# A change to a kernel

A Trainium2 kernel in raw Bass. Each change is traced through the code before it is run; then its result is given, and at the end why.

## The kernel

This version passes the check below. Lines that stand in the diff are not repeated here, as marked.

~~~python
from contextlib import ExitStack
import numpy as np
import concourse.bass as bass
from concourse import mybir
ALU = mybir.AluOpType
ACT = mybir.ActivationFunctionType
AX_X = mybir.AxisListType.X
F32 = mybir.dt.float32
F32R = mybir.dt.float32r
U32 = mybir.dt.uint32
P = 128
F = 32
D = 64
O = 128
H = O // 2
TB = 8
N = TB * D
Q = 4
FQ = F // Q
# ... lines 20 to 36 stand in the diff
        for part in range(2):
            for m in range(FQ):
                row_f[q * 32 + part * FQ + m] = q * FQ + m
    sel0 = np.zeros((P, C0, P), np.float32)
    for k in range(C0):
        for g in range(4):
            for i in range(F):
                shift = 16 if k == 4 else 4 * k + g
                sel0[row_f == (i + shift) % F, k, g * F + i] = 1.0
    sel1 = np.zeros((P, C1 // Q, P), np.float32)
    for c in range(C1 // Q):
        for j in range(2):
            sel1[(row_f >= 0) & (row_f % FQ == 2 * c + j), c, j * H:(j + 1) * H] = 1.0
    both = np.concatenate([sel0, sel1, np.eye(P, dtype=np.float32)[:, None, :]], axis=1)
    return np.ascontiguousarray(both.reshape(P, -1))
def dlrm_tower(nc, dense, ids, tables, Wt1, bt1, Wt2, bt2, Wt3, W0, b0, W1, b1, consts, out):
    B, ND = dense.shape
    TILES = B // TB
    BG = B // P
# ... lines 56 to 79 stand in the diff
        def pb(name, shape):
            return ctx.enter_context(nc.psum_tensor(name, shape, F32))
# ... lines 82 to 90 stand in the diff
        w0s = sb("w0s", [P, 20, F])
        w_hi = sb("w_hi", [P, C0 + C1, P], F32R)
        w_lo = sb("w_lo", [P, C0 + C1, P], F32R)
        b0_sb = sb("b0_sb", [P, 1])
        b1_sb = sb("b1_sb", [P, 1])
# ... lines 96 to 108 stand in the diff
        zA = sb("zA", [P, B])
        zB = sb("zB", [P, B])
        wtA = sb("wtA", [P, M1])
        wtB = sb("wtB", [P, M1])
        wt2 = sb("wt2", [P, K1, M2])
# ... lines 114 to 137 stand in the diff
        dense_t_done = sem("dense_t_done")
        hid_done = sem("hid_done")
        zeroed = sem("zeroed")
        parts_zeroed = sem("parts_zeroed")
        sel_done = sem("sel_done")
        w0s_done = sem("w0s_done")
        w1s_done = sem("w1s_done")
        transposed = sem("transposed")
        w_hi_done = sem("w_hi_done")
        w_lo_done = sem("w_lo_done")
        rem_w_done = sem("rem_w_done")
        dense_done = sem("dense_done")
        x_in = [sem(f"x_in{k}") for k in range(NBUF)]
        spread_done = sem("spread_done")
        mult_done = sem("mult_done")
        hi_done = sem("hi_done")
        pool_lo_done = sem("pool_lo_done")
        dve_lo_done = sem("dve_lo_done")
        prod_done = sem("prod_done")
        out0_read = sem("out0_read")
        out1_read = sem("out1_read")
        sum0_done = sem("sum0_done")
        sum1_done = sem("sum1_done")
        m1_done = sem("m1_done")
        h1_done = sem("h1_done")
        m2_done = sem("m2_done")
        h2_done = sem("h2_done")
        m3_done = sem("m3_done")
# ... lines 166 to 181 stand in the diff
        block = ctx.enter_context(nc.Block())
        @block.sync
        def _(sp):
            sp.dma_start(idx[:, :, :], ids.rearrange("(g p) f -> p g f", p=P)).then_inc(idx_in, 16)
            sp.dma_start(const[:, :, :], consts.rearrange("p (n m) -> p n m", m=P)).then_inc(c_in, 16)
            sp.dma_start(w0, W0).then_inc(w_in, 16)
            sp.dma_start(w1, W1.rearrange("o (h m) -> o h m", m=F)).then_inc(w_in, 16)
            sp.dma_start(b0_sb[:, :], b0.rearrange("(o a) -> o a", a=1)).then_inc(m_in, 16)
            sp.dma_start(b1_sb[:, :], b1.rearrange("(o a) -> o a", a=1)).then_inc(m_in, 16)
            sp.dma_start(dense_sb[:, :, :], dense.rearrange("(g p) n -> p g n", p=P)).then_inc(m_in, 16)
            sp.wait_ge(zeroed, 2)
            sp.dma_start(wtA[0:ND, :], Wt1[3 * H:3 * H + ND, :]).then_inc(m_in, 16)
            sp.dma_start(wtA[H:P, :], Wt1[0:H, :]).then_inc(m_in, 16)
            sp.dma_start(wtB[:, :], Wt1[H:3 * H, :]).then_inc(m_in, 16)
            sp.dma_start(wt2[:, :, :], Wt2.rearrange("(k p) n -> p k n", p=P)).then_inc(m_in, 16)
# ... lines 197 to 234 stand in the diff
            sp.wait_ge(y_out, 16)
        @block.gpsimd
        def _(pool):
# ... lines 238 to 275 stand in the diff
                if model:
# ... lines 277 to 297 stand in the diff
                act.wait_ge(m1_done, k + 1)
                nc.scalar.activation(h1[:, k, :], mlp1(k), ACT.Relu, bias=bt1_sb[:, k:k + 1]).then_inc(h1_done, 1)
            for k in range(K2):
                act.wait_ge(m2_done, k + 1)
                nc.scalar.activation(h2[:, k, :], mlp2(k), ACT.Relu, bias=bt2_sb[:, k:k + 1]).then_inc(h2_done, 1)
            act.wait_ge(m3_done, 1)
            nc.scalar.activation(y[:, :], mlp3, ACT.Copy).then_inc(y_done, 1)
        @block.vector
        def _(dve):
            nc.vector.memset(parts[:, :, :].bitcast(F32), 0.0).then_inc(parts_zeroed, 1)
            dve.wait_ge(w_in, 32)
            step = F + 1
            def run(at, n):
                return w0[:, at:at + step * (n - 1) + 1:step]
            nc.vector.tensor_copy(w0s[:, 0, :], run(0, F))
            for s in range(1, F // 2):
                nc.vector.tensor_tensor(w0s[:, s, 0:F - s], run(s, F - s), run(F * s, F - s), ALU.add)
                nc.vector.tensor_tensor(w0s[:, s, F - s:F], run(F * (F - s), s), run(F - s, s), ALU.add)
            for r in range(4):
# ... lines 317 to 379 stand in the diff
        def _(pe):
# ... lines 381 to 394 stand in the diff
            last.then_inc(dense_t_done, 1)
            pe.wait_ge(sel_done, 1)
# ... lines 397 to 424 stand in the diff
                    if not (layer == 0 and c == C0 - 1):
# ... lines 426 to 441 stand in the diff
            for k in range(K1):
                nc.tensor.matmul(mlp1(k), wtA[:, k * P:(k + 1) * P], zA[:, :], start=True, stop=False)
                nc.tensor.matmul(mlp1(k), wtB[:, k * P:(k + 1) * P], zB[:, :], start=False, stop=True).then_inc(m1_done, 1)
            for j in range(K2):
                for k in range(K1):
                    pe.wait_ge(h1_done, k + 1)
                    last = nc.tensor.matmul(mlp2(j), wt2[:, k, j * P:(j + 1) * P], h1[:, k, :], start=(k == 0), stop=(k == K1 - 1))
                last.then_inc(m2_done, 1)
            for k in range(K2):
                pe.wait_ge(h2_done, k + 1)
                last = nc.tensor.matmul(mlp3, wt3[:, k:k + 1], h2[:, k, :], start=(k == 0), stop=(k == K2 - 1))
            last.then_inc(m3_done, 1)
_INS = (["dense_ctx", "ids"] + [f"tbl_{f}" for f in range(F)]
        + ["W_top1", "b_top1", "W_top2", "b_top2", "W_top3", "L0_rec_W0", "L0_rec_b0", "L0_rec_W1", "L0_rec_b1"])
def kernel(**inputs):
    import numpy as _np
    import concourse.bacc as _bacc
    from concourse import mybir as _mybir
    from concourse.bass_utils import run_bass_kernel_spmd as _run
    nc = _bacc.Bacc("TRN2", target_bir_lowering=False, num_devices=1)
    arrays, aps = {}, []
    for name in _INS:
        a = _np.ascontiguousarray(inputs[name])
        arrays[f"in_{name}"] = a
        aps.append(nc.dram_tensor(f"in_{name}", a.shape, _mybir.dt.from_np(a.dtype), kind="ExternalInput").ap())
    c = constants()
    arrays["in_constants"] = c
    c_ap = nc.dram_tensor("in_constants", c.shape, _mybir.dt.from_np(c.dtype), kind="ExternalInput").ap()
    out = nc.dram_tensor("out", (inputs["ids"].shape[0], 1), _mybir.dt.float32, kind="ExternalOutput").ap()
    dlrm_tower(nc, aps[0], aps[1], aps[2:2 + F], *aps[2 + F:], c_ap, out)
    r = _run(nc, [arrays], core_ids=[0])
    return r.results[0]["out"]
~~~

## The check

Each version is built for the chip and then run in the instruction-level simulator with its race detector on. The run must end, and the outputs must be finite and agree with the reference within bounds. A version can fail by a data race, a semaphore race, a deadlock, NaN or inf, wrong values, a read of memory that it has not written, or a refusal by the build. The simulator fills memory that was never written with NaN and refuses most reads of bytes that still belong to an earlier tile.

## Change 1, to the kernel above

~~~diff
--- before.py
+++ after.py
@@ -20,17 +20,24 @@
 C0 = 5
 C1 = H * F // P
 NBUF = 4
-ZBUF = 4
-LAG = 3
-GMAX = 3
+PAIR = 2
+RING = 6
+ZRING = 4
+LAG = 4
+AHEAD = 2
 ORDER1 = [(n % Q) * (C1 // Q) + n // Q for n in range(C1)]
-SLOTS = [(0, [0, 1, 2]), (0, [3, 4])]
-for a, b in ((0, 3), (3, 6), (6, 9), (9, 12), (12, 14), (14, 16)):
-    SLOTS.append((1, ORDER1[a:b]))
+PAIRS1 = [ORDER1[a:a + PAIR] for a in range(0, C1, PAIR)]
+SLOTS = [
+    (0, [0, 1], "pool"), (0, [2, 3], "vector"), (1, PAIRS1[0], "pool"), (0, [4], "vector"),
+    (1, PAIRS1[1], "pool"), (1, PAIRS1[2], "pool"), (1, PAIRS1[3], "vector"), (1, PAIRS1[4], "pool"),
+    (1, PAIRS1[5], "pool"), (1, PAIRS1[6], "vector"), (1, PAIRS1[7], "pool"),
+]
 S = len(SLOTS)
-POOL_SHARE = [2, 1, 2, 2, 2, 2, 1, 1]
+FIRST0, LAST0, FIRST1, LAST1 = 0, 3, 2, S - 1
+BANKS = [0, 1, 2, 0, 2, 1, 0, 1, 2, 1, 2]
+POOL_SLOTS = [s for s in range(S) if SLOTS[s][2] == "pool"]
 def slots_of(i, tiles):
-    return [s for s in range(S) if (s >= 2 or i < tiles) and (s < 2 or i > 0)]
+    return [s for s in range(S) if (i > 0 if SLOTS[s][0] else i < tiles)]
 def constants():
     row_f = np.full(P, -1)
     for q in range(Q):
@@ -56,24 +63,32 @@
     M1, M2 = Wt1.shape[1], Wt2.shape[1]
     K1, K2 = M1 // P, M2 // P
     NC = C0 + C1 // Q + 1
+    PIECES = BG * Q
     x_dram = nc.dram_tensor("x_dram", (F, B, D), F32).ap()
     parts_dram = nc.dram_tensor("parts_dram", (Q, 2, FQ, B, D), F32).ap()
-    def group(i, s):
-        if isinstance(i, int) and i == 0:
-            return s
-        if isinstance(i, int) and i == TILES:
-            return S * i - S + s
-        return S * i + (s + 2 - S)
-    def residue(model, s, n):
-        edge = model in (0, TILES)
-        return (s if edge else s + 2) % n
     everything = [(i, s) for i in range(TILES + 1) for s in slots_of(i, TILES)]
+    def number(i, model, s, which=("pool", "vector")):
+        chosen = [g for g in everything if SLOTS[g[1]][2] in which]
+        per = sum(x[2] in which for x in SLOTS)
+        at = chosen.index((model, s))
+        return at if isinstance(i, int) else i * per + (at - model * per)
     def before(i, model, s, lag):
         at = everything.index((model, s)) - lag
-        if at < 0:
-            return None
+        return at_group(i, model, at) if at >= 0 else None
+    def at_group(i, model, at):
         mi, ms = everything[at]
         return i + (mi - model) if mi != model else i, mi, ms
+    def last_user(i, model, s, buffer):
+        for at in range(everything.index((model, s)) - 1, -1, -1):
+            if buffer(everything[at][1]) == buffer(s):
+                return at_group(i, model, at)
+        return None
+    def bank(s):
+        return BANKS[s]
+    def part_buffer(s):
+        return s % RING
+    def z_buffer(s):
+        return POOL_SLOTS.index(s) % ZRING if s in POOL_SLOTS else None
     with ExitStack() as ctx:
         def sb(name, shape, dt=F32):
             return ctx.enter_context(nc.sbuf_tensor(name, shape, dt))
@@ -82,9 +97,11 @@
         def sem(name):
             return ctx.enter_context(nc.semaphore(name))
         idx = sb("idx", [P, BG, F], mybir.dt.int32)
-        emb = sb("emb", [P, BG, F, D])
-        emb_hi = sb("emb_hi", [P, F, D], F32R)
-        emb_lo = sb("emb_lo", [P, F, D], F32R)
+        idx_now = sb("idx_now", [P, FQ], mybir.dt.int32)
+        EMB = Q + AHEAD
+        emb = sb("emb", [P, EMB, FQ, D])
+        emb_hi = sb("emb_hi", [P, EMB, FQ, D], F32R)
+        emb_lo = sb("emb_lo", [P, EMB, FQ, D], F32R)
         const = sb("const", [P, NC, P])
         sel = sb("sel", [P, NC - 1, P], F32R)
         ident = const[:, NC - 1, :]
@@ -96,13 +113,13 @@
         x4 = sb("x4", [P, NBUF, N])
         parts = sb("parts", [P, NBUF, N], F32R)
         hid = sb("hid", [P, NBUF, N])
-        z = sb("z", [P, ZBUF, GMAX, N])
+        z = sb("z", [P, ZRING, PAIR, N])
+        z_hi = sb("z_hi", [P, RING, PAIR, N], F32R)
+        z_lo = sb("z_lo", [P, RING, PAIR, N], F32R)
         z_flat = z[:, :, :, :].rearrange("p b k n -> p (b k n)")
         w0 = z_flat[:, 0:F * F]
         w1 = z_flat[:, F * F:F * F + H * F].rearrange("p (h m) -> p h m", m=F)
-        w1s = z_flat[:, F * F + H * F:F * F + 2 * H * F].rearrange("p (m h) -> p m h", h=H)
-        z_hi = sb("z_hi", [P, ZBUF, GMAX, N], F32R)
-        z_lo = sb("z_lo", [P, ZBUF, GMAX, N], F32R)
+        w1s = hid[:, :, :].rearrange("p b n -> p (b n)").rearrange("p (m h) -> p m h", h=H)
         direct0 = sb("direct0", [P, N])
         direct1 = sb("direct1", [P, N])
         dense_sb = sb("dense_sb", [P, BG, ND])
@@ -114,24 +131,29 @@
         wt3 = sb("wt3", [P, K2])
         bt1_sb = sb("bt1_sb", [P, K1])
         bt2_sb = sb("bt2_sb", [P, K2])
-        h1 = emb[:, 0, :, :].rearrange("p f d -> p (f d)").rearrange("p (k b) -> p k b", k=K1)
-        h2 = emb[:, 1, 0:K2 * B // D, :].rearrange("p f d -> p (f d)").rearrange("p (k b) -> p k b", k=K2)
+        emb_flat = emb[:, :, :, :].rearrange("p e f d -> p (e f d)")
+        h1 = emb_flat[:, 0:K1 * B].rearrange("p (k b) -> p k b", k=K1)
+        h2 = emb_flat[:, K1 * B:(K1 + K2) * B].rearrange("p (k b) -> p k b", k=K2)
         y = sb("y", [1, B])
-        spread = [pb("spread0", [P, GMAX, N]), pb("spread1", [P, GMAX, N])]
+        spread = [pb(f"spread{k}", [P, PAIR, N]) for k in range(3)]
         out0 = pb("out0", [P, N])
         out1 = pb("out1", [P, N])
-        mlp3 = spread[1][0:1, 1, :]
+        mlp3 = spread[2][0:1, 0, :]
+        WGROUP = 3
+        WGROUPS = (C0 + C1) // WGROUP
+        def w_bank(g):
+            return spread[g % 3][:, 0, 0:WGROUP * P].rearrange("p (c n) -> p c n", n=P)
         def mlp1(k):
-            return spread[k // GMAX][:, k % GMAX, :]
+            return spread[k // PAIR][:, k % PAIR, :]
         def mlp2(k):
             return (out0, out1)[k][:, :]
         idx_in = sem("idx_in")
-        gathered = [sem(f"gathered{g}") for g in range(BG)]
+        gathered = [sem(f"gathered{p}") for p in range(EMB)]
         cut_hi = sem("cut_hi")
         cut_lo = sem("cut_lo")
-        stored_x = sem("stored_x")
-        stored_hi = sem("stored_hi")
-        stored_lo = sem("stored_lo")
+        stored = sem("stored")
+        idx_copied = sem("idx_copied")
+        loop_gathered = sem("loop_gathered")
         w_in = sem("w_in")
         c_in = sem("c_in")
         m_in = sem("m_in")
@@ -166,16 +188,22 @@
         y_done = sem("y_done")
         y_out = sem("y_out")
         LOADS = 16 * (Q + Q)
+        STORES = 16 * 3
         FIRST, LAST = 2, TILES - 2
-        assert (LAST - FIRST) % NBUF == 0
+        TURNS = (LAST - FIRST) // NBUF
+        BUSY = PIECES - EMB
+        assert (LAST - FIRST) % NBUF == 0 and BUSY % Q == Q - AHEAD and AHEAD == 2
         def iterations(eng, body):
             for i in range(FIRST):
-                body(i, i)
-            with eng.Fori(0, (LAST - FIRST) // NBUF) as turn:
+                body(i, i, None)
+            with eng.Fori(0, BUSY) as turn:
                 for r in range(NBUF):
-                    body(turn * NBUF + (FIRST + r), FIRST + NBUF + r)
+                    body(turn * NBUF + (FIRST + r), FIRST + NBUF + r, turn if r == NBUF - 1 else None)
+            with eng.Fori(BUSY, TURNS) as turn:
+                for r in range(NBUF):
+                    body(turn * NBUF + (FIRST + r), FIRST + NBUF + r, None)
             for i in range(LAST, TILES + 1):
-                body(i, i)
+                body(i, i, None)
         def landed(i, model):
             first = model % NBUF
             return (i - (first - NBUF)) * (LOADS // NBUF)
@@ -197,38 +225,48 @@
             sp.dma_start(wt3[:, :], Wt3.rearrange("(k p) n -> p (k n)", p=P), allow_slow_non_contiguous=True).then_inc(m_in, 16)
             sp.dma_start(bt1_sb[:, :], bt1.rearrange("(k p) -> p k", p=P), allow_slow_non_contiguous=True).then_inc(m_in, 16)
             sp.dma_start(bt2_sb[:, :], bt2.rearrange("(k p) -> p k", p=P), allow_slow_non_contiguous=True).then_inc(m_in, 16)
-            for g in range(BG):
-                rows = slice(g * P, (g + 1) * P)
-                sp.wait_ge(gathered[g], 16 * F)
-                sp.dma_start(x_dram[:, rows, :].rearrange("f b d -> b f d"), emb[:, g, :, :]).then_inc(stored_x, 16)
-                for part, (src, cut, stored) in enumerate(((emb_hi, cut_hi, stored_hi), (emb_lo, cut_lo, stored_lo))):
-                    sp.wait_ge(cut, g + 1)
-                    for q in range(Q):
-                        sp.dma_start(parts_dram[q, part, :, rows, :].rearrange("m b d -> b m d"),
-                                     src[:, q * FQ:(q + 1) * FQ, :].bitcast(F32)).then_inc(stored, 16)
-            sp.wait_ge(parts_zeroed, 1)
-            sp.wait_ge(stored_x, 16 * BG)
-            sp.wait_ge(stored_hi, 16 * Q * BG)
-            sp.wait_ge(stored_lo, 16 * Q * BG)
+            def store_piece(e, g, q):
+                rows, fields = bass.ds(g * P, P), bass.ds(q * FQ, FQ)
+                sp.dma_start(x_dram[fields, rows, :].rearrange("f b d -> b f d"), emb[:, e, :, :]).then_inc(stored, 16)
+                for part, src in enumerate((emb_hi, emb_lo)):
+                    dst = parts_dram.rearrange("q r m b d -> (q r m) b d")[bass.ds(q * (2 * FQ) + part * FQ, FQ), rows, :]
+                    sp.dma_start(dst.rearrange("m b d -> b m d"), src[:, e, :, :].bitcast(F32)).then_inc(stored, 16)
+            def store_ahead(e):
+                sp.wait_ge(cut_lo, e + 1)
+                store_piece(e, e // Q, e % Q)
             x_cols = x_dram.rearrange("f b d -> f (b d)")
             p_cols = parts_dram.rearrange("q r m b d -> q (r m) (b d)")
             def load(i, model):
                 buf = model % NBUF
                 cols = bass.ds(i * N, N)
                 for q in range(Q):
+                    sp.dma_start(parts[q * 32:q * 32 + 2 * FQ, buf, :].bitcast(F32), p_cols[q, :, cols]).then_inc(x_in[buf], 16)
+                for q in range(Q):
                     sp.dma_start(x4[q * 32:q * 32 + F, buf, :], x_cols[:, cols]).then_inc(x_in[buf], 16)
-                    sp.dma_start(parts[q * 32:q * 32 + 2 * FQ, buf, :].bitcast(F32), p_cols[q, :, cols]).then_inc(x_in[buf], 16)
+            for e in range(Q):
+                store_ahead(e)
+            sp.wait_ge(parts_zeroed, 1)
+            sp.wait_ge(stored, STORES * Q)
             for i in range(NBUF):
                 load(i, i)
+            for e in range(Q, EMB):
+                store_ahead(e)
+            sp.wait_ge(stored, STORES * EMB)
             def body(i, model):
-                if 0 < model <= TILES - NBUF:
-                    sp.wait_ge(spread_done, group(i, S - 1) + 1)
-                    load(i + (NBUF - 1), model + NBUF - 1)
+                sp.wait_ge(spread_done, number(i, model, LAST1) + 1)
+                load(i + (NBUF - 1), model + NBUF - 1)
             body(1, 1)
-            with sp.Fori(0, (LAST - FIRST) // NBUF - 1) as turn:
+            with sp.Fori(0, BUSY) as turn:
                 for r in range(NBUF):
                     body(turn * NBUF + (FIRST + r), FIRST + NBUF + r)
-            for i in range(LAST - NBUF, TILES):
+                piece = turn + EMB
+                sp.wait_ge(cut_lo, piece + 1)
+                store_piece(0, piece // Q, piece % Q)
+                sp.wait_ge(stored, STORES * (piece + 1))
+            with sp.Fori(BUSY, TURNS - 1) as turn:
+                for r in range(NBUF):
+                    body(turn * NBUF + (FIRST + r), FIRST + NBUF + r)
+            for i in range(LAST - NBUF, TILES - NBUF + 1):
                 body(i, i)
             sp.wait_ge(y_done, 1)
             sp.dma_start(out.rearrange("(a b) n -> a (b n)", a=1), y[:, :]).then_inc(y_out, 16)
@@ -238,38 +276,66 @@
             nc.gpsimd.memset(wtA[:, :], 0.0).then_inc(zeroed, 1)
             nc.gpsimd.memset(zA[:, :], 0.0).then_inc(zeroed, 1)
             pool.wait_ge(idx_in, 16)
-            for g in range(BG):
-                for f in range(F):
+            for e in range(EMB):
+                for f in range(FQ):
+                    field = e % Q * FQ + f
                     pool.indirect_dma_start(
-                        emb[:, g, f, :], None, tables[f],
-                        bass.IndirectOffsetOnAxis(ap=idx[:, g, f:f + 1].bitcast(U32), axis=0),
-                    ).then_inc(gathered[g], 16)
-            def body(i, model):
+                        emb[:, e, f, :], None, tables[field],
+                        bass.IndirectOffsetOnAxis(ap=idx[:, e // Q, field:field + 1].bitcast(U32), axis=0),
+                    ).then_inc(gathered[e], 16)
+            def body(i, model, between=()):
+                between = list(between)
                 for s in slots_of(model, TILES):
-                    n, buf = group(i, s), residue(model, s, ZBUF)
-                    k = POOL_SHARE[s]
-                    pool.wait_ge(hi_done, n + 1)
-                    nc.gpsimd.tensor_tensor(z_lo[:, buf, 0:k, :], z[:, buf, 0:k, :],
-                                            z_hi[:, buf, 0:k, :].bitcast(F32), ALU.subtract).then_inc(pool_lo_done, 1)
-            iterations(pool, body)
+                    if s in POOL_SLOTS:
+                        pool.wait_ge(hi_done, number(i, model, s) + 1)
+                        buf = part_buffer(s)
+                        nc.gpsimd.tensor_tensor(z_lo[:, buf, :, :], z[:, z_buffer(s), :, :],
+                                                z_hi[:, buf, :, :].bitcast(F32), ALU.subtract).then_inc(pool_lo_done, 1)
+                        if between:
+                            between.pop(0)()
+            def busy_turn(turn, k, g):
+                q = (k + AHEAD) % Q
+                def fetch_indices():
+                    pool.wait_ge(stored, STORES * (turn + EMB))
+                    nc.gpsimd.tensor_copy(idx_now[:, :], idx[:, g, q * FQ:(q + 1) * FQ]).then_inc(idx_copied, 1)
+                    pool.wait_ge(idx_copied, turn + 1)
+                def gather(f):
+                    pool.indirect_dma_start(
+                        emb[:, 0, f, :], None, tables[q * FQ + f],
+                        bass.IndirectOffsetOnAxis(ap=idx_now[:, f:f + 1].bitcast(U32), axis=0),
+                    ).then_inc(loop_gathered, 16)
+                steps = [fetch_indices] + [lambda f=f: gather(f) for f in range(FQ)]
+                for r in range(NBUF):
+                    body(turn * NBUF + (FIRST + r), FIRST + NBUF + r, steps[3 * r:3 * r + 3])
+            for i in range(FIRST):
+                body(i, i)
+            with pool.Fori(0, BUSY // Q) as v:
+                for k in range(Q):
+                    busy_turn(v * Q + k, k, bass.ds(v + (1 + (k >= Q - AHEAD)), 1))
+            for k in range(BUSY % Q):
+                busy_turn(BUSY // Q * Q + k, k, BG - 1)
+            with pool.Fori(BUSY, TURNS) as turn:
+                for r in range(NBUF):
+                    body(turn * NBUF + (FIRST + r), FIRST + NBUF + r)
+            for i in range(LAST, TILES + 1):
+                body(i, i)
         @block.scalar
         def _(act):
             act.wait_ge(w_in, 32)
             nc.scalar.activation(w1s.rearrange("p m h -> p h m"), w1, ACT.Copy).then_inc(w1s_done, 1)
             act.wait_ge(c_in, 16)
             nc.scalar.activation(sel[:, :, :], const[:, 0:NC - 1, :], ACT.Copy).then_inc(sel_done, 1)
-            for c in range(0, C0 + C1, GMAX):
-                act.wait_ge(transposed, c // GMAX + 1)
-                nc.scalar.activation(w_hi[:, c:c + GMAX, :], spread[c // GMAX % 2][:, :, 0:P], ACT.Copy).then_inc(w_hi_done, 1)
-            for g in range(BG):
-                act.wait_ge(gathered[g], 16 * F)
-                if g:
-                    act.wait_ge(stored_hi, 16 * Q * g)
-                    act.wait_ge(cut_lo, g)
-                nc.scalar.activation(emb_hi[:, :, :], emb[:, g, :, :], ACT.Copy).then_inc(cut_hi, 1)
+            for g in range(WGROUPS):
+                act.wait_ge(transposed, g + 1)
+                nc.scalar.activation(w_hi[:, g * WGROUP:(g + 1) * WGROUP, :], w_bank(g), ACT.Copy).then_inc(w_hi_done, 1)
+            def cut(e):
+                nc.scalar.activation(emb_hi[:, e, :, :], emb[:, e, :, :], ACT.Copy).then_inc(cut_hi, 1)
+            for e in range(Q):
+                act.wait_ge(gathered[e], 16 * FQ)
+                cut(e)
             act.wait_ge(m_in, 16 * 10)
             def evacuate0(i, model):
-                act.wait_ge(prod_done, group(i, 1) + 1)
+                act.wait_ge(prod_done, number(i, model, LAST0) + 1)
                 buf = model % NBUF
                 nc.scalar.activation(hid[0:H, buf, :], out0[0:H, :], ACT.Relu, bias=b0_sb[0:H, :])
                 nc.scalar.activation(hid[H:P, buf, :], out0[0:H, :], ACT.Relu, bias=b0_sb[0:H, :]).then_inc(hid_done, 1)
@@ -277,21 +343,32 @@
                     act.wait_ge(sum0_done, i)
                 nc.scalar.activation(direct0[H:P, :], out0[H:P, :], ACT.Relu, bias=b0_sb[H:P, :]).then_inc(out0_read, 1)
             def evacuate1(t, model):
-                act.wait_ge(prod_done, group(t + 1, S - 1) + 1)
+                act.wait_ge(prod_done, number(t + 1, model + 1, LAST1) + 1)
                 if model:
                     act.wait_ge(sum1_done, t)
                 nc.scalar.activation(direct1[:, :], out1[:, :], ACT.Relu, bias=b1_sb[:, :]).then_inc(out1_read, 1)
-            def body(i, model):
+            def body(i, model, turn):
                 for s in slots_of(model, TILES):
-                    n, buf, k = group(i, s), residue(model, s, ZBUF), len(SLOTS[s][1])
-                    act.wait_ge(mult_done, n + 1)
-                    if before(i, model, s, ZBUF):
-                        act.wait_ge(prod_done, n + (1 - ZBUF))
-                    nc.scalar.activation(z_hi[:, buf, 0:k, :], z[:, buf, 0:k, :], ACT.Copy).then_inc(hi_done, 1)
-                    if s == (1 if model == 0 else 5) and model < TILES:
+                    k, on_pool = len(SLOTS[s][1]), s in POOL_SLOTS
+                    act.wait_ge(mult_done, number(i, model, s) + 1)
+                    if (old := last_user(i, model, s, part_buffer)):
+                        act.wait_ge(prod_done, number(*old) + 1)
+                    src = z[:, z_buffer(s), 0:k, :] if on_pool else spread[bank(s)][:, 0:k, :]
+                    nc.scalar.activation(z_hi[:, part_buffer(s), 0:k, :], src, ACT.Copy).then_inc(hi_done, 1)
+                    if (model, s) == (1, 1):
+                        evacuate0(0, 0)
+                    if s == 8 and 0 < model < TILES:
                         evacuate0(i, model)
-                    if s == (5 if model == TILES else 3) and model >= 2:
+                    if s == (7 if model == TILES else 4) and model >= 2:
                         evacuate1(i - 2, model - 2)
+                    if (model, s) == (1, 6):
+                        for e in range(Q, EMB):
+                            act.wait_ge(gathered[e], 16 * FQ)
+                            cut(e)
+                    if s == 6 and turn is not None:
+                        act.wait_ge(loop_gathered, 16 * FQ * (turn + 1))
+                        act.wait_ge(stored, STORES * (turn + EMB))
+                        cut(0)
             iterations(act, body)
             evacuate1(TILES - 1, TILES - 1)
             for k in range(K1):
@@ -317,63 +394,69 @@
                 nc.vector.tensor_copy(w0s[:, 16 + r, 0:F // 2], run(F // 2, F // 2))
                 last = nc.vector.tensor_copy(w0s[:, 16 + r, F // 2:F], run(F * (F // 2), F // 2))
             last.then_inc(w0s_done, 1)
-            for c in range(0, C0 + C1, GMAX):
-                dve.wait_ge(w_hi_done, c // GMAX + 1)
-                nc.vector.tensor_tensor(w_lo[:, c:c + GMAX, :], spread[c // GMAX % 2][:, :, 0:P],
-                                        w_hi[:, c:c + GMAX, :].bitcast(F32), ALU.subtract).then_inc(w_lo_done, 1)
-            dve.wait_ge(w_lo_done, (C0 + C1) // GMAX)
+            for g in range(WGROUPS):
+                dve.wait_ge(w_hi_done, g + 1)
+                part = slice(g * WGROUP, (g + 1) * WGROUP)
+                nc.vector.tensor_tensor(w_lo[:, part, :], w_bank(g), w_hi[:, part, :].bitcast(F32), ALU.subtract).then_inc(w_lo_done, 1)
+            dve.wait_ge(w_lo_done, WGROUPS)
             for a in (F, 3 * F):
                 last = nc.vector.tensor_copy(w_hi[a:a + F, C0 - 1, :], w_lo[a:a + F, C0 - 1, :])
             last.then_inc(rem_w_done, 1)
             dve.wait_ge(zeroed, 2)
             dve.wait_ge(dense_t_done, 1)
             nc.vector.tensor_copy(zA[0:ND, :], out0[0:ND, :]).then_inc(dense_done, 1)
-            for g in range(BG):
-                dve.wait_ge(cut_hi, g + 1)
-                if g:
-                    dve.wait_ge(stored_lo, 16 * Q * g)
-                nc.vector.tensor_tensor(emb_lo[:, :, :], emb[:, g, :, :], emb_hi[:, :, :].bitcast(F32),
+            def cut(e, number):
+                dve.wait_ge(cut_hi, number + 1)
+                nc.vector.tensor_tensor(emb_lo[:, e, :, :], emb[:, e, :, :], emb_hi[:, e, :, :].bitcast(F32),
                                         ALU.subtract).then_inc(cut_lo, 1)
+            for e in range(Q):
+                cut(e, e)
             def low_parts(i, model, s):
-                n, buf, k = group(i, s), residue(model, s, ZBUF), len(SLOTS[s][1])
-                a = POOL_SHARE[s]
-                dve.wait_ge(hi_done, n + 1)
-                if s == 1:
-                    nc.vector.tensor_tensor(z_hi[H:P, buf, 1, :], z[H:P, buf, 1, :], z_hi[H:P, buf, 1, :].bitcast(F32),
+                buf, src = part_buffer(s), spread[bank(s)]
+                dve.wait_ge(hi_done, number(i, model, s) + 1)
+                if SLOTS[s][1] == [C0 - 1]:
+                    nc.vector.tensor_tensor(z_hi[H:P, buf, 0, :], src[H:P, 0, :], z_hi[H:P, buf, 0, :].bitcast(F32),
                                             ALU.subtract).then_inc(dve_lo_done, 1)
                 else:
-                    nc.vector.tensor_tensor(z_lo[:, buf, a:k, :], z[:, buf, a:k, :], z_hi[:, buf, a:k, :].bitcast(F32),
+                    nc.vector.tensor_tensor(z_lo[:, buf, :, :], src[:, :, :], z_hi[:, buf, :, :].bitcast(F32),
                                             ALU.subtract).then_inc(dve_lo_done, 1)
             def sum_over_d(dst, src, i, done):
                 nc.vector.tensor_reduce(dst[:, bass.ds(i * TB, TB)], src.rearrange("p (b d) -> p b d", d=D),
                                         AX_X, ALU.add).then_inc(done, 1)
-            def body(i, model):
+            def body(i, model, turn):
                 for s in slots_of(model, TILES):
-                    n, buf, k = group(i, s), residue(model, s, ZBUF), len(SLOTS[s][1])
-                    layer = SLOTS[s][0]
-                    dve.wait_ge(spread_done, n + 1)
-                    if layer == 0 and s == 0:
+                    layer, k = SLOTS[s][0], len(SLOTS[s][1])
+                    dve.wait_ge(spread_done, number(i, model, s) + 1)
+                    if s == FIRST0:
                         dve.wait_ge(x_in[model % NBUF], landed(i, model))
-                    if s == 2:
+                    if s == FIRST1:
                         dve.wait_ge(hid_done, i)
-                    if before(i, model, s, ZBUF):
-                        dve.wait_ge(pool_lo_done, n + (1 - ZBUF))
+                    dst = spread[bank(s)][:, 0:k, :]
+                    if s in POOL_SLOTS:
+                        dst = z[:, z_buffer(s), 0:k, :]
+                        if (old := last_user(i, model, s, z_buffer)):
+                            dve.wait_ge(pool_lo_done, number(*old, ("pool",)) + 1)
                     factor = x4[:, model % NBUF, :] if layer == 0 else hid[:, (model - 1) % NBUF, :]
-                    nc.vector.tensor_tensor(z[:, buf, 0:k, :], spread[s % 2][:, 0:k, :],
+                    nc.vector.tensor_tensor(dst, spread[bank(s)][:, 0:k, :],
                                             factor.unsqueeze(1).broadcast_to([P, k, N]), ALU.mult).then_inc(mult_done, 1)
-                    if (one := before(i, model, s, 1)):
-                        low_parts(*one)
-                    if s == 7 and 0 < model < TILES:
+                    old = before(i, model, s, 1)
+                    if old and old[2] not in POOL_SLOTS:
+                        low_parts(*old)
+                    if s == LAST1 and 0 < model < TILES:
                         dve.wait_ge(out0_read, i + 1)
                         sum_over_d(zA[H:P, :], direct0[H:P, :], i, sum0_done)
-                    if s == 3 and model == 1:
+                    if (model, s) == (1, 5):
                         dve.wait_ge(out0_read, 1)
                         sum_over_d(zA[H:P, :], direct0[H:P, :], 0, sum0_done)
-                    if s == (7 if model == TILES else 5) and model >= 2:
+                    if s == (9 if model == TILES else 7) and model >= 2:
                         dve.wait_ge(out1_read, i - 1)
                         sum_over_d(zB, direct1[:, :], i - 2, sum1_done)
+                    if (model, s) == (1, 8):
+                        for e in range(Q, EMB):
+                            cut(e, e)
+                    if s == 8 and turn is not None:
+                        cut(0, turn + EMB)
             iterations(dve, body)
-            low_parts(TILES, TILES, S - 1)
             dve.wait_ge(out1_read, TILES)
             sum_over_d(zB, direct1[:, :], TILES - 1, sum1_done)
         @block.tensor
@@ -381,14 +464,14 @@
             pe.wait_ge(c_in, 16)
             pe.wait_ge(w0s_done, 1)
             pe.wait_ge(w1s_done, 1)
-            for c in range(C0 + C1):
-                at = c // GMAX
-                if c % GMAX == 0 and at >= 2:
-                    pe.wait_ge(w_lo_done, at - 1)
-                src = w0s[:, 4 * c:4 * c + 4, :] if c < C0 else w1s[:, 2 * (c - C0):2 * (c - C0) + 2, :]
-                last = nc.tensor.transpose(spread[at % 2][:, c % GMAX, 0:P], src, ident)
-                if c % GMAX == GMAX - 1:
-                    last.then_inc(transposed, 1)
+            for g in range(WGROUPS):
+                if g >= 3:
+                    pe.wait_ge(w_lo_done, g - 2)
+                for k in range(WGROUP):
+                    c = g * WGROUP + k
+                    src = w0s[:, 4 * c:4 * c + 4, :] if c < C0 else w1s[:, 2 * (c - C0):2 * (c - C0) + 2, :]
+                    last = nc.tensor.transpose(w_bank(g)[:, k, :], src, ident)
+                last.then_inc(transposed, 1)
             pe.wait_ge(m_in, 16 * 10)
             for g in range(BG):
                 last = nc.tensor.transpose(out0[0:ND, g * P:(g + 1) * P], dense_sb[:, g, :], ident)
@@ -397,28 +480,30 @@
             pe.wait_ge(rem_w_done, 1)
             pe.wait_ge(dense_done, 1)
             def spread_group(i, model, s):
-                layer, chunks = SLOTS[s]
-                if s == 0:
+                layer, chunks, _ = SLOTS[s]
+                if s == FIRST0:
                     pe.wait_ge(x_in[model % NBUF], landed(i, model))
-                if before(i, model, s, 2):
-                    pe.wait_ge(mult_done, group(i, s) - 1)
+                if (old := last_user(i, model, s, bank)):
+                    if old[2] in POOL_SLOTS:
+                        pe.wait_ge(mult_done, number(*old) + 1)
+                    else:
+                        pe.wait_ge(dve_lo_done, number(*old, ("vector",)) + 1)
                 for at, c in enumerate(chunks):
                     if layer == 0:
                         w, x = sel[:, c, :], parts[:, model % NBUF, :]
                     else:
                         q, buf = c // (C1 // Q), (model - 1) % NBUF
                         w, x = sel[32 * q:32 * q + 32, C0 + c % (C1 // Q), :], parts[32 * q:32 * q + 32, buf, :]
-                    last = nc.tensor.matmul(spread[s % 2][:, at, :], w, x, start=True, stop=True)
+                    last = nc.tensor.matmul(spread[bank(s)][:, at, :], w, x, start=True, stop=True)
                 last.then_inc(spread_done, 1)
             def products(i, model, s):
-                layer, chunks = SLOTS[s]
-                buf, base, out_bank = residue(model, s, ZBUF), (0, C0)[layer], (out0, out1)[layer]
-                if s == 0 and model > 0:
+                layer, chunks, kind = SLOTS[s]
+                buf, base, out_bank = part_buffer(s), (0, C0)[layer], (out0, out1)[layer]
+                if s == FIRST0 and model > 0:
                     pe.wait_ge(out0_read, i)
-                if s == 2 and model > 1:
+                if s == FIRST1 and model > 1:
                     pe.wait_ge(out1_read, i - 1)
-                pe.wait_ge(pool_lo_done, group(i, s) + 1)
-                pe.wait_ge(dve_lo_done, group(i, s) + 1)
+                pe.wait_ge(pool_lo_done if kind == "pool" else dve_lo_done, number(i, model, s, (kind,)) + 1)
                 passes = []
                 for at, c in enumerate(chunks):
                     passes.append((w_hi[:, base + c, :], z_hi[:, buf, at, :]))
@@ -426,16 +511,16 @@
                         passes.append((w_lo[:, base + c, :], z_hi[:, buf, at, :]))
                         passes.append((w_hi[:, base + c, :], z_lo[:, buf, at, :]))
                 for m, (w, x) in enumerate(passes):
-                    last = nc.tensor.matmul(out_bank[:, :], w, x, start=(s in (0, 2) and m == 0),
-                                            stop=(s in (1, 7) and m == len(passes) - 1))
+                    last = nc.tensor.matmul(out_bank[:, :], w, x, start=(s in (FIRST0, FIRST1) and m == 0),
+                                            stop=(s in (LAST0, LAST1) and m == len(passes) - 1))
                 last.then_inc(prod_done, 1)
-            def body(i, model):
+            def body(i, model, turn):
                 for s in slots_of(model, TILES):
                     spread_group(i, model, s)
                     if (old := before(i, model, s, LAG)):
                         products(*old)
             iterations(pe, body)
-            for s in range(S - LAG, S):
+            for _, s in everything[-LAG:]:
                 products(TILES, TILES, s)
             pe.wait_ge(sum0_done, TILES)
             pe.wait_ge(sum1_done, TILES)
~~~

### Trace

1. The hunks in order.
- Constants: slots of at most PAIR=2 chunks, S=11, RING=6, ZRING=4, LAG=4, BANKS over three spread tensors.
- Helpers: `number`, `at_group`, `last_user`, `part_buffer`, `z_buffer`.
- SBUF: `emb`, `emb_hi`, `emb_lo` now hold EMB=6 pieces; `idx_now` is new; `z`, `z_hi`, `z_lo` are reshaped; `w1s` moves into `hid`; `h1`, `h2` become flat views of `emb`.
- PSUM: three spread pairs, `mlp1`, `mlp3` and `w_bank` views.
- Semaphores: `stored`, `idx_copied`, `loop_gathered`.
- sync: stores, loads and the busy loop. gpsimd: gathers inside the loop. scalar: cuts. vector: multiplication, low parts, cuts. tensor: new waits.

2. Sizes. N=8*64=512, so one [P,2,N] spread takes two banks. Three take six, and out0 and out1 make eight. `w_bank` uses 3*128=384 columns, inside one bank. C1=64*32/128=16, C0+C1=21, WGROUPS=7. `z` per partition is 4*2*512=4096 floats; `w0` takes 1024 and `w1` 64*32=2048, so 3072 fit. `w1s` takes 2048 floats, and `hid` holds 4*512=2048. Both fit.

3. SBUF total, if B=512 (BG=4, TILES=64). z 16 KiB; z_hi and z_lo 6*2*2048=24 KiB each, before 24 each for z, z_hi and z_lo. Emb before: BG*8 KiB + 16 KiB = 48 at BG=4; now 6*8*64*4=12 KiB each, 36 KiB. Growth is negative, so space closes.

4. B from the asserts. PIECES=4*BG, BUSY=4*BG-6, BUSY%4=2=Q-AHEAD. TILES=16*BG, TURNS=(16BG-4)/4=4BG-1. BUSY is below TURNS-1=4BG-2. `h1` needs K1*B and `h2` K2*B inside 6*512=3072 floats. mlp1(k) is [P,B] against N=512, so B=512, and `mlp2` uses two outs, K2≤2. K1=4 gives (4+2)*512=3072, exactly fitting. `mlp1` before allowed K1≤6; K1=4 fits. K1 itself stands in unprinted input data.

5. The `number` helper. For tile 0, slots are layer 0: 0,1,3 (SLOTS[s][0]==0). For tiles 1 to TILES-1, all 11. Group number at model 1 slot 0 is 3. For symbolic i the step is per=11, or pool 7 (0,2,4,5,7,8,10... ) POOL_SLOTS is checked: kinds are pool, vector, pool, vector, pool, pool, vector, pool, pool, vector, pool, so pool = [0,2,4,5,7,8,10], seven, and vector = [1,3,6,9], four. A symbolic `number` gives i*per + (at - model*per), affine and right.
For integer i, `at = chosen.index((model, s))` with i=model: `body(1,1)` fits.
In `before`, `i + (mi-model)` for symbolic keeps symbolic. For integers at the tail, model equals i. In iterations, i in LAST..TILES are integers equal to model.

6. Layer 0 product order: tile i slots 0,1,3; FIRST0=0, LAST0=3. The layer 1 start is slot 2 and LAST1=10. Tile TILES has slots 2,4..10, so eight. everything[-4:] = 7,8,9,10 of TILES, matching the tail with LAG 4.
ORDER1 places each chunk once across PAIRS1, eight pairs in slots 2,4,5,6,7,8,9,10. SLOTS cover chunk 0..4 of layer 0.

7. PE spread against banks. Banks: s0→0, s1→1, s2→2, s3→0, s4→2, s5→1, s6→0, s7→1, s8→2, s9→1, s10→2.
Slot 3 follows slot 0 (pool): waits mult_done. Slot 4 follows 2 (pool). Slot 5 follows 1 (vector): waits dve_lo_done for 1. Slot 6 follows 3 (vector). Slot 7 follows 5. Slot 8 follows 4. Slot 9 follows 7. Slot 10 follows 8. Next tile's 0 follows 6 (vector), next 1 follows 9 (vector), next 2 follows 10.
For a vector slot the scalar engine reads the bank for z_hi before `low_parts` waits hi_done, so dve_lo_done covers that read. For a pool slot mult_done covers the only reader, the product going to `z`.

8. Does PE deadlock? Spread of slot 6 needs dve_lo of slot 3. Vector does `low_parts(3)` after the multiplication of slot 4, which needs no spread after 4. PE issues spread 4 and 5 before 6. Slot 5 waits dve_lo of 1, done after mult 2. Next 0 waits low_parts(6), after mult 7. Next 1 waits low_parts(9), after mult 10. In order PE has issued those. `products` with lag 4: after spread of slot n, PE runs products n-4, waiting on pool or vector lo. Vector low n-4 comes after mult n-3, already spread. Scalar hi of slot n-4 waits mult n-4 and product of its `last_user` of part_buffer.

9. Part ring with s%6: 0,6 →0; 1,7→1; 2,8→2; 3,9→3; 4,10→4; 5→5. Slot 6 user is slot 0, six back. The next tile's 0 follows slot 6: distance 11-6=5. Scalar hi at group n needs product n-5, which PE issues after spread n-1. Vector mult n needs spread n, and PE after spread n-1 waits for product n-5, whose inputs are from n-5. No cycle. Tile 0 to tile 1: slots 0,1,3 then 0 of tile 1, distance 3; hi(1,0) waits product (0,0), which PE issues after spread at index 4, i.e. (1,1). Spread (1,1) bank 1: last user is (0,1), vector, needs dve_lo (0,1), done after mult (0,3). Spread (1,0) bank 0: last user is (0,3), vector; dve_lo of (0,3) is done after mult (1,0), which needs spread (1,0).

10. Is that last sentence a cycle? `spread_group(1,1,0)`: `last_user` walks back from index 3: at=2 is (0,3), and `bank(3)`=0 equals bank(0)=0. `old[2]`=3 is not in POOL_SLOTS, so PE waits `dve_lo_done` ≥ number(0,0,3,vector)+1 = 2. Vector: in body(0), s=0: before none; s=1: old is (0,0), a pool slot, none; s=3: old is slot 1, low_parts(1), dve_lo_done=1. Then tile 1 s=0: `dve.wait_ge(spread_done, number+1 = 4)` comes before `low_parts(0,3)`. PE has not issued spread (1,0), as it waits for dve_lo_done 2.

11. Step 5 takes tile 0 to hold slots 0,1,3. `slots_of(0)` is `[s for s in range(S) if (i > 0 if SLOTS[s][0] else i < tiles)]`: with i=0, layer 1 slots are out, layer 0 slots 0,1,3 are in. So `everything` is (0,0),(0,1),(0,3),(1,0). Does another line issue low_parts(0,3)? Vector calls `low_parts` only at `if old and old[2] not in POOL_SLOTS`, after mult of the current slot. The old trailing call is removed, and it covered only the last tile. PE issues in program order and its wait stands before the matmuls of (1,0); no other engine increments spread_done.

12. Can dve_lo_done reach 2 otherwise? Its two increments are both in `low_parts`. The weight stage uses w_lo_done and the pieces use cut_lo. `x_in` and `landed` do not alter it. spread_done after tile 0 is 3, vector wants 4; dve_lo_done is 1, PE wants 2. Nothing breaks this ring.

13. Remaining places. The idx gather: pool waits stored for the earlier piece before overwriting idx_now and emb slot 0; loop_gathered is complete before the next stored count can be reached. `w1s` in `hid` is read by PE transposes before hid is written. `mlp3` in spread[2] leaves mlp1's four blocks alone. None comes before tile 1.

14. Weighing: the stall at PE's wait for (1,0) is independent of timing and comes at the second tile, before any output. The pool, scalar and sync queues then wait too. The forecast is a deadlock, certain on every schedule.

Verdict before the run: it deadlocks (chance of passing: 3 in 100).

### Result

The version deadlocked.

~~~text
DeadlockException: Deadlock detected!
simulate(): machine quiescent with 47 timeline(s) still parked — deadlock:
  core 0 I-118: parked on SemWait { wait: SyncWait { sync_type: semaphore, id: 108, ant_name: Some("cut_lo"), wait_mode: sem_ge_imm, wait_value: Some(5), wait_reg: None }, receive_overhead_ns: 0 }
  core 0 I-1681: parked on SemWait { wait: SyncWait { sync_type: semaphore, id: 132, ant_name: Some("mult_done"), wait_mode: sem_ge_imm, wait_value: Some(4), wait_reg: None }, receive_overhead_ns: 4 }
  core 0 I-2508: parked on SemWait { wait: SyncWait { sync_type: semaphore, id: 131, ant_name: Some("spread_done"), wait_mode: sem_ge_imm, wait_value: Some(4), wait_reg: None }, receive_overhead_ns: 11 }
  core 0 I-3514: parked on SemWait { wait: SyncWait { sync_type: semaphore, id: 135, ant_name: Some("dve_lo_done"), wait_mode: sem_ge_imm, wait_value: Some(2), wait_reg: None }, receive_overhead_ns: 29 }
~~~

## Trying a fix

Steps 10 to 12 found this ring. `dve_lo_done` at 2 is the tensor engine's wait before the spread of (1, 0). `spread_done` at 4 is the vector engine's, ahead of `low_parts(0, 0, 3)`. `mult_done` 4 and `cut_lo` 5 follow. The repair must issue those low parts before that wait.

~~~diff
--- before.py
+++ after.py
@@ -427,4 +427,9 @@
                 for s in slots_of(model, TILES):
                     layer, k = SLOTS[s][0], len(SLOTS[s][1])
+                    old = before(i, model, s, 1)
+                    low_due = old is not None and old[2] not in POOL_SLOTS
+                    if low_due and bank(old[2]) == bank(s):
+                        low_parts(*old)
+                        low_due = False
                     dve.wait_ge(spread_done, number(i, model, s) + 1)
                     if s == FIRST0:
@@ -440,7 +445,6 @@
                     nc.vector.tensor_tensor(dst, spread[bank(s)][:, 0:k, :],
                                             factor.unsqueeze(1).broadcast_to([P, k, N]), ALU.mult).then_inc(mult_done, 1)
-                    old = before(i, model, s, 1)
-                    if old and old[2] not in POOL_SLOTS:
-                        low_parts(*old)
+                    if low_due:
+                        low_parts(*before(i, model, s, 1))
                     if s == LAST1 and 0 < model < TILES:
                         dve.wait_ge(out0_read, i + 1)
~~~

Only (0, 3) followed by (1, 0) joins a vector slot to a next slot on its bank, so one call moves and the counts keep their order. `hi_done` 3 needs only the third multiplication. Keeping `BANKS` also lets the spread of (1, 3) precede `hid_done` 1, which moving slot 3 to bank 2 would prevent. The remaining risk is a race or wrong index in the later loops, which this stop hid; their counts hold when recounted. Chance of passing: 85 in 100.

The patched version failed with a data race.

~~~text
RaceCondition: Single-core race (core 0)
WRITE(z_lo) without proper synchronization with prior op READ(z_lo) which is PE instruction #2722, but this WRITE is only synchronized with PE instructions through #2719.
Prior Instruction I-4204 :  PE Matmult out=[dt.float32@out1_set:[[512, 128], [1, 512]]] in=[dt.float32r@z_lo_set:[[6144, 128], [1, 512]], dt.float32r@w_hi_set+1792:[[2688, 128], [1, 128]]] start_tensor_calc=False stop_tensor_calc=False tile_size=(128, 128) tile_position=(0, 0) 
Current Instruction I-1311 :  PL TensorTensor wait:S[hi_done]>=59 out=[dt.float32r@z_lo_set:[[6144, 128], [1, 1024]]] in=[dt.float32@z_set:[[4096, 128], [1, 1024]], dt.float32@z_hi_set:[[6144, 128], [1, 1024]]] op=AluOpType.subtract  update:S[pool_lo_done]++1
~~~

### A second try, on top of the first

The first fault is gone: the run is past the second tile, and one that the deadlock hid now shows. The write to `z_lo` waits for `hi_done` 59, that is 3 + 5 * 11 + 1, the count of slot 0 in tile 6. With B = 512, `BUSY` is 10, so the pool engine's tail `for k in range(BUSY % Q)` calls `busy_turn` with plain turns 8 and 9. `body` then gets `i` = 34 beside `model` = 6, and `number` returns `at` for any plain `i`, ignoring the 28 tiles between. The wait has long been met, so the write can precede the tensor engine's read of slot 6, chunk 9. The repair must count those tiles. The affine form also equals `at` where `i` is `model`, so mending `number` covers every plain call.

~~~diff
--- before.py
+++ after.py
@@ -72,5 +72,5 @@
         per = sum(x[2] in which for x in SLOTS)
         at = chosen.index((model, s))
-        return at if isinstance(i, int) else i * per + (at - model * per)
+        return i * per + (at - model * per)
     def before(i, model, s, lag):
         at = everything.index((model, s)) - lag
~~~

For tile 34, slot 0 the wait becomes 3 + 33 * 11 + 1 = 367, the scalar engine's own count, and the other tiles of turns 8 and 9 follow alike. Loop values already used this form, and unrolled tiles with `i` equal to `model` keep their numbers. `stored` and `idx_copied` already use the true turn there. The remaining risk is a fault after tile 34, in the second loop or where the MLP reuses `emb` and the spread banks; none was found in the printed lines. Chance of passing: 88 in 100.

The patched version passed the check.

The run confirms both mends together in the simulator; the patched version was not run on a chip. The patch cures both faults and keeps the rings, banks and in-loop gathers. It gives up only the multiplication of (1, 0) ahead of the low parts of (0, 3). Calling them right after the multiplication of (0, `LAST0`) would serve too. The first try's "their counts hold when recounted" was false: `number` miscounted in turns 8 and 9.

## Why change 1 failed

The deciding rule comes from the code: a wait in an in-order queue must not precede the increment on which its own release depends. Before the change the low parts were cut from `z` in SBUF, so a spread bank was free once `mult_done` had counted the multiplication. A vector slot now keeps its product in the bank, which stays taken until the low parts are cut, one slot late. A chip would hang too: the Trainium skill's page on debugging hangs lists an unsatisfiable set of semaphore waits as a usual cause.

The second fault has its own rule: a wait for at least a count orders only the increments up to that count. Where an earlier tile has already met it, it does not hold back the later tile's work, so a wait that is to order that tile needs the count of the true tile. Before the change every plain `i` reached the pool engine's `body` beside an equal `model`, and the old `group` counted from `i` itself. The new `number` took `at` from `model` for a plain `i`, and the unrolled turns after the pool loop passed it an `i` that differs.

The trace in hindsight. The forecast was right. Step 10 decided it, and steps 11 and 12 excluded another source of the increment. The first run settled the doubt at the edge from tile 0 to tile 1.

Step 5 is false where it takes a plain `i` as "with i=model". That holds for the unrolled first and last tiles, but not for the pool engine's turns 8 and 9. The stall at tile 1 hid this miscount, and the second run showed it as a data race. The corrected `number` in the patched version removes it.

Step 7 names no kind in "next 2 follows 10". Slot 10 is a pool slot, as step 5 lists, so PE waits there for `mult_done`. This does not touch the forecast.

Step 13 is false in "None comes before tile 1": the copy to `w1s` in `hid` and its transposes come before tile 0. They finish before the stall, so the forecast stands.

To carry over. When PSUM banks are reassigned and a consumer's work trails one slot behind, trace the short first tile into the second: the bank distance there can shrink to one slot, although every full tile is sound. Where a helper chooses by `isinstance(i, int)`, check every caller that passes an integer different from the model.
